# A change to a kernel

A Trainium2 kernel in raw Bass. Each change is traced through the code before it is run; then its result is given, and at the end why.

## The inputs

From the reference program:

~~~python
kernel_name = 'mk_gps_d1_gnn_r8_ea4e23'
~~~

The reference program's inputs, by name, type and shape:

~~~text
x: float32 [12500, 256]
src: int32 [212500]
dst: int32 [212500]
edge_weight: float32 [212500]
L0_gnn_weight: float32 [256, 256]
L0_mix_Wqkv: float32 [768, 256]
L0_mix_ln1_g: float32 [256]
L0_mix_ln1_b: float32 [256]
L0_mix_W1: float32 [256, 256]
L0_mix_b1: float32 [256]
L0_mix_W2: float32 [256, 256]
L0_mix_b2: float32 [256]
L0_mix_ln2_g: float32 [256]
L0_mix_ln2_b: float32 [256]
L0_ffn_attention_mask: float32 [8, 1, 1, 512]
L0_ffn_wr: float32 [256, 1]
L0_ffn_br: float32 [1]
L0_ffn_w1: float32 [256, 1024]
L0_ffn_b1: float32 [1024]
L0_ffn_w2: float32 [1024, 256]
L0_ffn_b2: float32 [256]
~~~

## The kernel

This version passes the check below. Parts that the changes do not touch are left out, as marked.

~~~python
import concourse.bass as bass
from concourse import mybir
from contextlib import ExitStack
import numpy as np
N, C, E, HEADS, HID, NQKV = 12500, 256, 212500, 8, 1024, 768
P = 128
CC = C // P
NT = (N + P - 1) // P
LASTROWS = N - (NT - 1) * P
KEEP = max(1, int(0.5 * N)) - 1
FP = -(-KEEP // (2 * P))
EPS_LN, EPS_ATTN = 1e-5, 1e-6
T = 13
SBE = T * P
NSB = -(-E // SBE)
EPAD = NSB * SBE
ETAIL = E - (NSB - 1) * SBE
PC = 7
S = 2 * PC
# ... lines 20 to 23 left out
GS = 256
GP = GS // 2
RW = C + 2
RG = 8
NGMAX = (EPAD + NSB * NT + NT * (GS - 1)) // GS
NGROUPS = 1 + NGMAX + RG + 1
GJ = -(-NGROUPS // P)
# ... lines 31 to 35 left out
G = 7
# ... lines 37 to 40 left out
def gps_layer_kernel(nc, x, src, dst, edge_weight, gnn_w, wqkv, ln1_g, ln1_b, w1, b1, w2, b2,
                     ln2_g, ln2_b, wr, br, fw1, fb1, fw2, fb2, out):
    F32, BF16, F16, I32, U32 = (mybir.dt.float32, mybir.dt.bfloat16, mybir.dt.float16, mybir.dt.int32,
                                mybir.dt.uint32)
    ALU, ACT, AX = mybir.AluOpType, mybir.ActivationFunctionType, mybir.AxisListType
    ds = bass.ds
    SIGN = -2147483648
# ... lines 48 to 58 left out
    with ExitStack() as ctx:
        def sb(name, shape, dt=F32):
            return ctx.enter_context(nc.sbuf_tensor(name, shape, dt))
        def sem(name):
            return ctx.enter_context(nc.semaphore(name))
        acc = sb("acc", [P, NT * C])
# ... lines 65 to 74 left out
        br_c = sb("br_c", [P, 1])
        ident = sb("ident", [P, P])
        ident_b = sb("ident_b", [P, P], BF16)
        before = sb("before", [P, P], BF16)
        ones_b = sb("ones_b", [P, P], BF16)
# ... lines 80 to 82 left out
        one = sb("one", [P, 1])
        cols = sb("cols", [P, P])
# ... lines 85 to 87 left out
        rowbuf = sb("rowbuf", [P, 2 * S, RW])
        node = sb("node", [P, 12 * C])
        mb = sb("mainbuf", [P, 5824])
# ... lines 91 to 100 left out
        firstb = sb("firstb", [P, NSB], I32)
        stats = sb("stats", [P, G, 6])
        mvs = sb("mvs", [P, G, 2])
        newt = sb("newt", [P, 3, 8])
# ... lines 105 to 107 left out
        tk = sb("tk", [P, 8])
        tki = tk[:, :].bitcast(I32)
        spare = sb("spare", [P, 1])
# ... lines 111 to 117 stand in the diff
        gcol = sb("gcol", [P, 1])
        pbc = sb("pbc", [P, 1])
        real = sb("real", [P, 1])
        def part(at, *shape, of=acc):
            n = int(np.prod(shape))
            ap = of[:, at:at + n]
            if len(shape) == 1:
                return ap
            if len(shape) == 2:
                return ap.rearrange("p (a b) -> p a b", a=shape[0])
            return ap.rearrange("p (a b c) -> p a b c", a=shape[0], b=shape[1])
        def half(at, n, of, dt=BF16):
# ... lines 130 to 147 left out
        at = 6 * SBE + SBE // 2
# ... lines 149 to 178 left out
        rowflat = rowbuf[:, :, :].rearrange("p a b -> p (a b)")
# ... lines 180 to 197 left out
        qTm, xnb, xb, x1, x1T, hT = (part(2 * C * k, 2, C, of=node) for k in range(6))
        sums = part(0, KB, 2 * C, of=node)
        ohw = part(0, 2, BT * P, of=mb)
        gb_row = mb[0:1, 1024:1024 + GJ * P].bitcast(I32)
        vec2 = part(2048, 2, C, of=mb)
        FB2, WR = range(2)
        wts, idx, place, rstd = (part(2560 + k * NT, NT, of=mb) for k in range(4))
        mv = part(2560 + 4 * NT, NT, 2, of=mb)
# ... lines 206 to 213 stand in the diff
        wsel, wmask = part(4880, 2, 2, of=mb), part(4884, 2, of=mb)
        LT = NT // G
        lots = half(0, 2 * LT * P, mb).rearrange("p (k t e) -> p k t e", k=2, t=LT)
        spots = half(10752, 2 * FP * NT, acc).rearrange("p (j t) -> p j t", t=NT)
# ... lines 218 to 227 stand in the diff
        fhT = rowflat[:, 0:2 * 8 * 2 * P].rearrange("p (s m r) -> p s m r", s=2, m=HID // P)
        ps = ctx.enter_context(nc.psum_tensor("ps", [P, 8, 512], F32))
# ... lines 230 to 234 left out
        (padset, src_in, dst_in, ew_in, wraw_in, iotas, consts, dstep, pstep) = (sem(n) for n in (
            "padset", "src_in", "dst_in", "ew_in", "wraw_in", "iotas", "consts", "dstep", "pstep"))
        (raw_ready, tab_mm, tab_read, viol_ready, viol_mm, flag_ready) = (sem(n) for n in (
            "raw_ready", "tab_mm", "tab_read", "viol_ready", "viol_mm", "flag_ready"))
        (browr_ready, brow_out, wmix_out, wmix_in, tabs_done) = (sem(n) for n in (
            "browr_ready", "brow_out", "wmix_out", "wmix_in", "tabs_done"))
        browb_in = [sem(f"browb_in{k}") for k in range(QD)]
        (ohT_ready, ht_mm, scan_done, pairs_ready, tri_mm, bias_ready, rts_ready, prod_made, slot_mm) = (
            sem(n) for n in ("ohT_ready", "ht_mm", "scan_done", "pairs_ready", "tri_mm", "bias_ready", "rts_ready",
                             "prod_made", "slot_mm"))
        (slotr_ready, slot_tr, slots_done, g_ready, cs_mm, d_ready, delta_mm, first_ready, first_mm) = (
            sem(n) for n in ("slotr_ready", "slot_tr", "slots_done", "g_ready", "cs_mm", "d_ready", "delta_mm",
                             "first_ready", "first_mm"))
        (meta_ready, gb_ready, gb_out, gb_in, del_ready) = (sem(n) for n in (
            "meta_ready", "gb_ready", "gb_out", "gb_in", "del_ready"))
        cleared, cleared_first, clear_ok = sem("cleared"), sem("cleared_first"), sem("clear_ok")
        xg_in = [sem(f"xg_in{s}") for s in range(2)]
        xg_out = [sem(f"xg_out{s}") for s in range(2)]
        xn_out = [sem(f"xn_out{s}") for s in range(2)]
        (xn_ready, tr_mm, xnT_ready, sup_mm, sup_ready, rest_ready, spl_done) = (sem(n) for n in (
            "xn_ready", "tr_mm", "xnT_ready", "sup_mm", "sup_ready", "rest_ready", "spl_done"))
        (ohs_ready, rhs_ready, perm_mm, w_ready, drel_ready, loc_ready, drelT_mm, drw_ready, g_made, pos_mm,
         pos_read, pos_ready, ohtA_ready, ohtB_ready, exp_mm, row_ready, meta_out, ds_out) = (sem(n) for n in (
# ... lines 258 to 260 left out
        win_in = [sem(f"win_in{k}") for k in range(2)]
        drw_out = [sem(f"drw_out{k}") for k in range(2)]
        drb_in = [sem(f"drb_in{k}") for k in range(2)]
        scat = [sem(f"scattered{k}") for k in range(2)]
        dsg_ready, gath, gadd = sem("dsg_ready"), sem("gathered"), sem("gadd")
        xnTb_in = [sem(f"xnTb_in{u}") for u in range(2)]
        (q_mm, kv_mm, elu_a, elu_v, kv_acc, kvb_ready) = (sem(n) for n in (
            "q_mm", "kv_mm", "elu_parts", "elu_done", "kv_acc", "kvb_ready"))
        q_out = [sem(f"q_out{k}") for k in range(2)]
        (qT_in, xnb_in, x_in, t_mm, x1_ready, x1T_mm, x1T_ready, h_mm, h_ready, y_mm, mix_done) = (sem(n) for n in (
            "qT_in", "xnb_in", "x_in", "t_mm", "x1_ready", "x1T_mm", "x1T_ready", "h_mm", "h_ready", "y_mm",
            "mix_done"))
# ... lines 273 to 279 stand in the diff
        (x3T_mm, x3T_ready, fh_mm, fh_ready, fy_mm, o_ready) = (sem(n) for n in (
            "x3T_mm", "x3T_ready", "fh_mm", "fh_ready", "fy_mm", "o_ready"))
# ... lines 282 to 288 stand in the diff
        base_in = [sem(f"base_in{s}") for s in range(2)]
        EXP0, ROW0, LEFT0, MIX0, X10, H0, NORM0 = PC, 2, 2, 2, 2, 2, NG
        ELUA0, ELUV0, KVACC0, QOUT0 = 10, 6, 2, 16
# ... lines 292 to 298 stand in the diff
        block = ctx.enter_context(nc.Block())
        tiles_of = lambda d: d.rearrange("(t p) c -> t p c", p=P)
        lanes = lambda d: d.rearrange("t p c -> p t c")
        def clear(eng, table, i, done):
            at = eng.value_load(table[0:1, ds(i, 1)], min_val=0, max_val=(NGROUPS - 1) * GS)
            eng.dma_start(rows_d[ds(at, GS), :].rearrange("(p k) f -> p (k f)", p=P), zrow[:, :]).then_inc(done, 16)
        def blocks_of_main(eng, step, chain=None, mixed=0, attention=True):
            if attention:
                with eng.Fori(0, NA // 2) as h:
# ... lines 308 to 314 left out
            turns = (NA - 5) // 4
# ... lines 316 to 338 left out
        def _(sp):
# ... lines 340 to 349 left out
            for k, (a, n) in enumerate(((wqkv, 6), (w1, 2), (w2, 2))):
                at = (0, 6, 8)[k]
                sp.dma_start(wraw[:, at:at + n, :], a.rearrange("(k p) c -> p k c", p=P)).then_inc(wraw_in, 16)
# ... lines 353 to 505 left out
            sp.dma_start(gb_row[0:1, :], row(gb_d)).then_inc(gb_in, 16)
            for k, v in enumerate((fb2, wr.rearrange("a b -> (a b)"))):
                sp.dma_start(vec2[:, k, :], v.partition_broadcast(P)).then_inc(w2_in, 16)
            for k in range(2):
                sp.wait_ge(scat[k], 16 * PC * (NSB // 2))
            steps = sp.value_load(meta[0:1, 1:2], min_val=1, max_val=NGMAX // RG + 1)
            with sp.Fori(0, steps) as i:
                for k in range(KB):
                    sp.wait_ge(grp_mm, RG * i + 2 * k + 2)
                    sp.dma_start(rowbuf[:, k * BT:(k + 1) * BT, :].rearrange("p (g k) f -> p g (k f)", g=2),
                                 rows_d[ds((RG * i + 2 * k + 1) * GS, 2 * GS), :].rearrange(
                                     "(g p k) f -> p g (k f)", g=2, p=P)).then_inc(r_in[k], 16)
            sp.wait_ge(perm_mm, NSB)
            sp.wait_ge(rhs_ready, NSB)
# ... lines 520 to 529 stand in the diff
                        base_out[s], 16)
                    sp.dma_start(out[(NT - 1) * P:N, :], rows_[0:LASTROWS, G - 1, :]).then_inc(base_out[s], 16)
                else:
                    sp.dma_start(lanes(tiles_of(out[0:(NT - 1) * P, :])[ds(G * g, G)]), rows_).then_inc(base_out[s], 16)
            with sp.Fori(0, NG // 2 - 1) as i:
# ... lines 535 to 539 left out
        def _(pool):
# ... lines 541 to 551 left out
            g.memset(ones_b[:, :], 1.0).then_inc(iotas, 1)
# ... lines 553 to 559 left out
            with pool.Fori(0, NG // 2) as i:
                chain.enter(i, 2 * G * 2)
                for n in range(2 * G):
# ... lines 563 to 568 left out
                    pool.sem_inc(passed, 1)
                    g_link(g.tensor_copy(mid, r))
                    g.tensor_tensor(lo, r, mid, ALU.subtract).then_inc(spl_done, 1)
# ... lines 572 to 575 left out
            chain.wait()
# ... lines 577 to 584 left out
            def step(h, k, att=None, last_att=False, mix=None, front=False, mid=False, back=False):
# ... lines 586 to 592 left out
                pool.sem_inc(passed, 1)
                with pool.If(wide > 0):
# ... lines 595 to 598 left out
                    pool.sem_inc(passed, 1)
                    for s in range(S):
# ... lines 601 to 604 left out
                        pool.sem_inc(passed, 1)
                        g.tensor_tensor(r, g3[:, 0:C], g3[:, C:2 * C], ALU.add).then_inc(gadd, 1)
                        pool.wait_ge(gadd, 2 * (S * i + s) + 1)
                        pool.sem_inc(passed, 1)
                        g.tensor_tensor(r, r, g3[:, 2 * C:3 * C], ALU.add).then_inc(gadd, 1)
                        pool.wait_ge(gadd, 2 * (S * i + s) + 2)
                        pool.sem_inc(passed, 1)
                for c in range(PC):
                    pool.wait_ge(row_ready, ROW0 + PC * i + c + 1)
                    pool.sem_inc(passed, 1)
# ... lines 615 to 620 left out
                    if c == 0 and back:
                        pool.wait_ge(x_in, 32 * (mix - 1))
                        pool.sem_inc(passed, 1)
                        g.tensor_tensor(xb, xb, vec[:, LN2B:LN2B + 1, :].to_broadcast([P, 2, C]),
# ... lines 625 to 627 left out
            with pool.Fori(1, NA // 2) as h:
                for k in range(2):
                    step(h, k)
# ... lines 631 to 650 stand in the diff
                        at = pool.value_load(gb_row[0:1, ds(group + 1, 1)], min_val=0, max_val=(NT - 1) * C)
                        pool.wait_ge(sums_ready, SUM0 + KB * i + k + 1)
# ... lines 653 to 662 stand in the diff
                if after:
                    pool.wait_ge(x3T_mm, i - 1)
                pool.sem_inc(passed, 1)
                for u in range(2):
                    g.indirect_dma_start(xc[s][:, u, :], None, rows_d[0:NT * P, :],
                                         bass.IndirectOffsetOnAxis(xid[:, s, u:u + 1], 0)).then_inc(xc_in[s], 16)
            def base_fetch(i, s):
                pool.wait_ge(idu_ready, i + 1)
                pool.sem_inc(passed, 1)
                for u in range(2):
                    g.indirect_dma_start(base[:, s, u * C:(u + 1) * C], None, out,
                                         bass.IndirectOffsetOnAxis(idu[:, s, u:u + 1], 0)).then_inc(base_in[s], 16)
            def rows_out(i, s):
                pool.wait_ge(o_ready, 2 * (i + 1))
                pool.sem_inc(passed, 1)
# ... lines 678 to 700 left out
        def _(pe):
            mm, tp = nc.tensor.matmul, nc.tensor.transpose
# ... lines 703 to 960 left out
            steps = pe.value_load(meta[0:1, 1:2], min_val=1, max_val=NGMAX // RG + 1)
            with pe.Fori(0, steps) as i:
                for k in range(KB):
                    pe.wait_ge(r_in[k], 16 * (i + 1))
                    pe.wait_ge(sums_ready, KB * i + k + 1)
                    for h in range(2):
                        grp = RG * i + 2 * k + h
                        for t in range(2):
                            pe.wait_ge(ohw_ready, 2 * grp + t + 1)
                            s = 2 * h + t
# ... lines 971 to 988 stand in the diff
                              start=i == 0, stop=i == NT - 1)
                last.then_inc(cnt_mm, 1)
            pe.wait_ge(fw_in, 32)
            def served_transpose(i, s, turn):
                pe.wait_ge(xc_in[s], 32 * (turn + 1))
                pe.wait_ge(x3T_ready, i + 1)
                for c in range(CC):
                    for u in range(2):
                        last = tp(ps[:, 0, (2 * c + u) * P:(2 * c + u + 1) * P], xc[s][:, u, c * P:(c + 1) * P],
# ... lines 998 to 1030 left out
        def _(act):
            A = nc.scalar.activation
# ... lines 1033 to 1041 left out
            act.sem_inc(stat_done, STAT0)
            wq = [wqkvT[:, 0, 0:512], wqkvT[:, 0, 512:768], wqkvT[:, 1, 0:512], wqkvT[:, 1, 512:768],
                  wmixs[:, 0:CC * C], wmixs[:, CC * C:2 * CC * C]]
            for job, o in enumerate(wq):
# ... lines 1046 to 1053 left out
                A(o, ps[:, job % 8, 0:o.shape[1]], ACT.Copy).then_inc(tab_read, 1)
# ... lines 1055 to 1064 left out
            def normalise(i, s):
                act.wait_ge(norm_ready, 2 * i + s + 1)
                for t in range(G):
                    A(x_g[s][:, t, :], x_g[s][:, t, :], ACT.Identity, scale=rs[:, t:t + 1],
                      bias=nb[:, t:t + 1]).then_inc(xn_ready, 1)
# ... lines 1070 to 1082 left out
            def ranks(j, par):
                act.wait_ge(bias_ready, j + 1)
                act.wait_ge(prod_made, QD * (j + 1))
                for k in range(QD):
                    A(rts[:, par, k, :], buf[:, k * P:(k + 1) * P], ACT.Identity,
                      bias=small[:, 3, k:k + 1]).then_inc(rts_ready, 1)
# ... lines 1089 to 1121 left out
            def evict(i, k, c):
                act.wait_ge(exp_mm, EXP0 + PC * i + c + 1)
                A(rowbuf[:, S * k + 2 * c:S * k + 2 * c + 2, 0:C],
                  ps[:, MSG + (k + c) % 2, :].rearrange("p (t c) -> p t c", t=2), ACT.Copy).then_inc(row_ready, 1)
            def elu_parts(n, u):
                act.wait_ge(elu_v, 3 * n + 3)
                act.wait_ge(q_mm, n + 1)
                A(eq[:, u, :], ps[:, QPS, u * C:(u + 1) * C], ACT.Exp).then_inc(elu_a, 1)
                A(rq[:, u, :], ps[:, QPS, u * C:(u + 1) * C], ACT.Relu).then_inc(elu_a, 1)
                act.wait_ge(kv_mm, n + 1)
                A(ek[:, u, :], ps[:, KVPS + u, 0:C], ACT.Exp).then_inc(elu_a, 1)
                A(rk[:, u, :], ps[:, KVPS + u, 0:C], ACT.Relu).then_inc(elu_a, 1)
# ... lines 1134 to 1136 left out
            def step(h, k, att=None, last_att=False, mix=None, front=False, mid=False, back=False):
# ... lines 1138 to 1143 left out
                A(rowbuf[:, S * k:S * (k + 1), C:RW], wl[:, k, :, 0:2], ACT.Copy).then_inc(meta_out, 1)
                A(dslot[:, k, :], wl[:, k, :, 2], ACT.Copy).then_inc(ds_out, 1)
# ... lines 1146 to 1149 left out
                if mid:
                    act.wait_ge(x1T_mm, mix)
                    A(x1T.rearrange("p c r -> p (c r)"), ps[:, XTPS, :], ACT.Copy).then_inc(x1T_ready, 1)
# ... lines 1153 to 1159 left out
                if mid:
                    act.wait_ge(h_mm, mix)
                    for m in range(CC):
                        A(hT[:, m, :], ps[:, HPS, m * C:(m + 1) * C], ACT.Gelu,
                          bias=b1_c[:, m:m + 1]).then_inc(h_ready, 1)
# ... lines 1165 to 1169 left out
                if front:
                    act.wait_ge(norm_ready, NORM0 + mix + 1)
                    for u in range(2):
                        A(x1[:, u, :], y2[:, u, :], ACT.Identity, scale=rs[:, FRONT + u:FRONT + u + 1],
                          bias=nb[:, FRONT + u:FRONT + u + 1]).then_inc(x1_ready, 1)
                if front and not mid:
                    A(spare[:, :], one[:, :], ACT.Gelu).then_inc(passed, 1)
# ... lines 1177 to 1182 left out
            def served_copy(i, s):
                act.wait_ge(x3T_mm, i + 1)
                A(x3T[:, s, :], ps[:, 0, :], ACT.Copy).then_inc(x3T_ready, 1)
            def hidden(i, s):
                for m in range(HID // P):
                    act.wait_ge(fh_mm, 8 * i + m + 1)
                    A(fhT[:, s, m, :], ps[:, 2 + m % 2, 0:C], ACT.Gelu_apprx_tanh,
                      bias=fb1_c[:, m:m + 1]).then_inc(fh_ready, 1)
            act.wait_ge(mix_done, MIX0 + 2 * NA)
            steps = act.value_load(meta[0:1, 1:2], min_val=1, max_val=NGMAX // RG + 1)
# ... lines 1193 to 1224 stand in the diff
                    act.wait_ge(x3_out[s], 8 * (n - s))
# ... lines 1226 to 1232 stand in the diff
                    A(x3[s][:, t * C:(t + 1) * C], acc[:, ds(n * GC + t * C, C)], ACT.Identity,
                      scale=twice[:, ds(G * n + t, 1)], bias=minus[:, ds(G * n + t, 1)]).then_inc(rows_ready, 1)
            act.wait_ge(norm_set, 4)
            for s in range(2):
                tail_rows(s, s, first=True)
            with act.Fori(1, NG // 2) as i:
                for s in range(2):
                    tail_rows(2 * i + s, s)
            act.wait_ge(grp_mm, GRP0 + RG * steps)
# ... lines 1242 to 1254 left out
        def _(dve):
# ... lines 1256 to 1267 left out
            v.memset(rsrc[96:P, pad].bitcast(I32), NT * P - 1).then_inc(padset, 1)
            v.memset(rdst[96:P, pad].bitcast(I32), 0).then_inc(padset, 1)
            v.memset(rew[96:P, pad], 0.0).then_inc(padset, 1)
            dve.wait_ge(iotas, 8)
            v.tensor_scalar(ident[:, :], cols[:, :], lane[:, 0:1], None, ALU.is_equal).then_inc(consts, 1)
            v.tensor_scalar(ident_b[:, :], cols[:, :], lane[:, 0:1], None, ALU.is_equal).then_inc(consts, 1)
            v.tensor_scalar(ident_h, cols[:, :], lane[:, 0:1], None, ALU.is_equal).then_inc(consts, 1)
            v.tensor_scalar(before[:, :], cols[:, :], lane[:, 0:1], None, ALU.is_gt).then_inc(consts, 1)
            v.tensor_scalar(tri, cols[:, :], lane[:, 0:1], None, ALU.is_gt).then_inc(consts, 1)
            v.tensor_scalar(maskc[:, NT - 1:NT], lane[:, 0:1], float(LASTROWS), None, ALU.is_lt).then_inc(consts, 1)
            v_link(v.memset(onecol, 0.0))
            v.memset(onecol[:, P - 1:P], 1.0).then_inc(consts, 1)
            v.memset(one[:, :], 1.0).then_inc(passed, 1)
            v.tensor_scalar(notlast[:, :], lane[:, :], float(NSB - 1), None, ALU.is_lt).then_inc(passed, 1)
# ... lines 1282 to 1285 left out
            v.sem_inc(t_read, TREAD0)
            dve.wait_ge(src_in, 48)
            si = rsrc.bitcast(I32)
            v.tensor_scalar(fbkt.bitcast(I32), si, 7, None, ALU.logical_shift_right).then_inc(raw_ready, 1)
            dve.wait_ge(raw_ready, 1)
            v.tensor_copy(fbkt, fbkt.bitcast(I32)).then_inc(raw_ready, 1)
            v.tensor_scalar(floc.bitcast(I32), si, P - 1, None, ALU.bitwise_and).then_inc(raw_ready, 1)
# ... lines 1293 to 1295 left out
            v.tensor_copy(floc, floc.bitcast(I32)).then_inc(raw_ready, 1)
            dve.wait_ge(dst_in, 48)
            di = rdst.bitcast(I32)
            v.tensor_tensor(fdrel, di, di[:, 0:1].to_broadcast([P, SBE]), ALU.subtract).then_inc(raw_ready, 1)
# ... lines 1300 to 1377 left out
            for k in range(3):
                b_, r_ = b2_parts[32 * k:32 * k + 1, :], vec[32 * k:32 * k + 1, B2, :]
# ... lines 1380 to 1573 left out
            def second_norm(m, part):
# ... lines 1575 to 1584 left out
                chain.wait()
# ... lines 1586 to 1635 left out
            places(0, 0)
            dve.wait_ge(w_in, 16 * 6)
# ... lines 1638 to 1649 stand in the diff
            v_link(v.tensor_scalar(turn_of, turn_of, float(NT), None, ALU.min))
            v_link(v.tensor_tensor_scan(turn_q, turn_one, turn_of, 0.0, ALU.add, ALU.min))
            chain.inc(v.tensor_scalar(turn_of, turn_q, 1.0, float(NT), ALU.is_lt, ALU.mult))
            v_link(v.tensor_scalar(turn_one, turn_q, float(NT), None, ALU.is_ge))
            chain.inc(v.tensor_reduce(tk[0:1, 7:8], turn_one, AX.X, ALU.add))
            chain.inc(v.scalar_tensor_tensor(turn_row, turn_q, -1.0, turn_of, ALU.add, ALU.add))
            chain.wait()
            v_link(v.tensor_scalar(tki[0:1, 6:7], tk[0:1, 7:8], -1.0, float(NTURN + 1), ALU.mult, ALU.add))
            v.sem_inc(norm_set, 1)
            with dve.Fori(0, steps) as i:
                for k in range(KB):
                    dve.wait_ge(r_in[k], 16 * (i + 1))
                    dve.wait_ge(grp_mm, RG * i + 2 * k + 6)
                    for s in range(BT):
                        r = BT * k + s
                        v.tensor_scalar(ohw[:, k % 2, s * P:(s + 1) * P], cols[:, :], rowbuf[:, r, C + 1:C + 2],
# ... lines 1666 to 1692 stand in the diff
                chain.inc(v.tensor_scalar(wmask[:, u:u + 1], lane[:, 0:1], float(KEEP - (2 * FP - 2 + u) * P), None,
                                          ALU.is_lt))
            wm, pen = scr[:, 0:NT], scr[:, NT:2 * NT]
# ... lines 1696 to 1744 stand in the diff
            take, other = ohb[:, 2, 0:NT], scr[:, 0:NT]
            v_link(v.tensor_copy(take, a))
# ... lines 1747 to 1754 stand in the diff
            pI, dI, rI = (scr[:, k * NT:(k + 1) * NT].bitcast(I32) for k in range(3))
            dv, md = scr[:, 3 * NT:4 * NT], idx
            v_link(v.tensor_copy(pI, place[:, :]))
            chain.inc(v.tensor_scalar(dI, pI, 7, None, ALU.logical_shift_right))
# ... lines 1759 to 1765 stand in the diff
            v.tensor_tensor(marks[:, 1, :, :], spots, tile_b.unsqueeze(1).to_broadcast([P, 2 * FP, NT]),
# ... lines 1767 to 1776 stand in the diff
                v.tensor_copy(xid[:, s, :], idl[:, 2 * s:2 * s + 2]).then_inc(xid_ready, 1)
            def numbers(i, s):
                dve.wait_ge(fo_free, i + 1)
# ... lines 1780 to 1786 stand in the diff
                v_link(v.tensor_tensor(fy[:, s, :].rearrange("p (u c) -> p u c", u=2),
                                       ps[:, 4 + s, :].rearrange("p (u c) -> p u c", u=2),
                                       vec2[:, FB2:FB2 + 1, :].to_broadcast([P, 2, C]), ALU.add))
                dve.wait_ge(base_in[s], 32 * (turn + 1))
                for u in range(2):
                    q = slice(u * C, (u + 1) * C)
                    v.scalar_tensor_tensor(fo[:, s, q], fy[:, s, q], wsel[:, s, u:u + 1], base[:, s, q],
                                           ALU.mult, ALU.add).then_inc(o_ready, 1)
# ... lines 1795 to 1801 stand in the diff
                numbers(2 * i + 2, 0)
                came(2 * i + 2, 0, i + 1)
                ffn_out(2 * i + 1, 1, i)
            chain.leave(FP // 2)
            v_link(v.tensor_tensor(wsel[:, 0, :], wsel[:, 0, :], wmask, ALU.mult))
            ffn_out(FP - 1, 0, FP // 2)
class Chain:
    def __init__(self, eng, sem):
        self.eng, self.sem, self.n, self.i = eng, sem, 0, None
    def inc(self, ins):
        ins.then_inc(self.sem, 1)
        self.n += 1
    def enter(self, i, per):
        self.before, self.n, self.i, self.per = self.n, 0, i, per
    def leave(self, count):
        assert self.n == self.per, (self.n, self.per)
        self.n, self.i = self.before + count * self.per, None
    def wait(self):
        at = self.n if self.i is None else self.before + self.i * self.per + self.n
        self.eng.wait_ge(self.sem, at)
    def link(self, ins):
        self.inc(ins)
        self.wait()
# ... lines 1825 to 1842 left out
~~~

## The check

Each version is built for the chip and then run in the instruction-level simulator with its race detector on. The run must end, and the outputs must be finite and agree with the reference within bounds. A version can fail by a data race, a semaphore race, a deadlock, NaN or inf, wrong values, a read of memory that it has not written, or a refusal by the build. The simulator fills memory that was never written with NaN and refuses most reads of bytes that still belong to an earlier tile.

## Change 1, to the kernel above

~~~diff
--- before.py
+++ after.py
@@ -111,7 +111,7 @@
         idu = sb("idu", [P, 2, 2], U32)
         cands = sb("cands", [P, 4, 3])
         candi = cands[:, :, :].bitcast(I32)
-        cntb = sb("cntb", [P, 3], BF16)
+        cntb = sb("cntb", [P, 8], BF16)
         small = sb("small", [P, 4, 4])
         d0f = sb("d0f", [P, 1])
         notlast = sb("notlast", [P, 1])
@@ -206,8 +206,9 @@
         scr = part(2560 + 6 * NT, 4 * NT, of=mb)
         ohb = half(2560 + 10 * NT, 4 * NT, mb).rearrange("p (k n) -> p k n", k=4)
         newt_t = part(2560 + 12 * NT, 3, NT, of=mb)
-        bits = part(2560 + 15 * NT, 16, 6, of=mb).bitcast(I32)
-        hits = part(4200, 3, NT, of=mb)
+        hits = rowflat[:, 3612:3612 + 7 * NT].rearrange("p (k n) -> p k n", k=7)
+        thr, over, steps7 = (part(5786 + 7 * k, 7, of=mb) for k in range(3))
+        thr_i, steps_i, found = thr.bitcast(I32), steps7.bitcast(I32), mb[:, 5807:5808].bitcast(I32)
         minus, twice, tile_b = part(4500, NT, of=mb), part(4600, NT, of=mb), half(4700, NT, mb)
         idl = mb[:, 4760:4760 + 2 * FP + 4].bitcast(U32)
         lid = part(4820, 2 * FP, of=mb)
@@ -218,10 +219,11 @@
         marks = half(5376, 4 * FP * NT, acc).rearrange("p (a j t) -> p a j t", a=2, t=NT)
         xid = posu[:, 0:4].rearrange("p (s u) -> p s u", s=2)
         x3 = [node[:, 0:GC], tabs[:, 2 * CC * HID:2 * CC * HID + GC]]
-        NTURN = NGMAX // RG + 1 + NT
+        NST = NGMAX // RG + 1
+        NTURN = NST + NT
         turn_of, turn_q, turn_one = (mb[0:1, 4900 + k * NTURN:4900 + (k + 1) * NTURN] for k in range(3))
         turn_row = mb[0:1, 4900 + 3 * NTURN:4900 + 4 * NTURN].bitcast(I32)
-        prod, dump = part(2048, C, of=node), part(2304, C, of=node)
+        dump_v, dump_a = part(0, 8, C, of=node), part(2304, C, of=node)
         sum1, mean_n, sum2 = part(4500, NT, of=mb), part(4600, NT, of=mb), newt_t[:, 2, :]
         x3T, fo, base, fy = (part(4 * C * k, 2, 2 * C) for k in range(4))
         xc = [part(16 * C + s * 2 * RW, 2, RW) for s in range(2)]
@@ -273,7 +275,7 @@
         fw_in, w_in, w2_in, t_read, xnb_read, xb_ready, y_left = (sem(n) for n in (
             "fw_in", "w_in", "w2_in", "t_read", "xnb_read", "xb_ready", "y_left"))
         rows_left, norm_ready = sem("rows_left"), sem("norm_ready")
-        passed, bits_ready = sem("passed"), sem("bits_ready")
+        passed = sem("passed")
         r_in = [sem(f"rows_in{k}") for k in range(KB)]
         (ohw_ready, grp_mm, acc_done, cnt_ready, cnt_mm) = (sem(n) for n in (
             "ohw_ready", "grp_mm", "acc_done", "cnt_ready", "cnt_mm"))
@@ -282,7 +284,7 @@
         sums_ready = sem("sums_ready")
         (rows_ready, norm_set, xid_ready, idu_ready, fo_out, fo_free) = (sem(n) for n in (
             "rows_ready", "norm_set", "xid_ready", "idu_ready", "fo_out", "fo_free"))
-        prod_ready, stat_done = sem("prod_ready"), sem("stat_done")
+        stat_done = sem("stat_done")
         x3_out = [sem(f"x3_out{s}") for s in range(2)]
         base_out = [sem(f"base_out{s}") for s in range(2)]
         xc_in = [sem(f"xc_in{s}") for s in range(2)]
@@ -292,7 +294,7 @@
         XNT0, SUP0, SPL0, RTS0, SLOT0, HT0 = 2, 2, 2, QD, QD, 2
         GRP0, SUM0, ACC0 = 2 * KB, KB, 2 * KB
         XT0, FH0 = 1, 2
-        TREAD0, FO0, STAT0 = 2, 2, 4
+        TREAD0, FO0, STAT0 = 2, 2, 3
         TAB = 6 + 16
         NA = NT // 2
         FRONT, BACK = 0, 2
@@ -520,10 +522,10 @@
             sp.dma_start(fw1_s, fw1.rearrange("(k p) c -> p k c", p=P)).then_inc(fw_in, 16)
             sp.dma_start(fw2_s, fw2.rearrange("(k p) c -> p k c", p=P)).then_inc(fw_in, 16)
             def tail_store(g, s, last=False):
-                sp.wait_ge(rows_ready, (2 * G + 1) * g + G + 1)
+                sp.wait_ge(rows_ready, 2 * G * g + G)
                 sp.dma_start(lanes(tiles_of(rows_d[0:NT * P, :])[ds(G * g, G)]), rowbuf[:, s * G:(s + 1) * G, :]).then_inc(
                     x3_out[s], 16)
-                sp.wait_ge(rows_ready, (2 * G + 1) * (g + 1))
+                sp.wait_ge(rows_ready, 2 * G * (g + 1))
                 rows_ = x3[s].rearrange("p (t c) -> p t c", t=G)
                 if last:
                     sp.dma_start(lanes(tiles_of(out[(NT - G) * P:(NT - 1) * P, :])), rows_[:, 0:G - 1, :]).then_inc(
@@ -631,20 +633,9 @@
             blocks_of_main(pool, step, attention=False)
             pool.sem_inc(acc_done, ACC0)
             pool.wait_ge(gb_in, 16)
-            g.iota(bits[:, :, :], [[2, 16], [0, 6]], base=0, channel_multiplier=0).then_inc(bits_ready, 1)
             pool.wait_ge(mix_done, MIX0 + 2 * NA)
             steps = pool.value_load(meta[0:1, 1:2], min_val=1, max_val=NGMAX // RG + 1)
-            pool.wait_ge(w2_in, 32)
-            pool.wait_ge(norm_set, 1)
-            turns = pool.value_load(tki[0:1, 6:7], min_val=2, max_val=NTURN)
-            def router(i):
-                c = pool.value_load(turn_row[0:1, ds(i, 1)], min_val=0, max_val=NT - 1)
-                pool.wait_ge(stat_done, 4 * i + STAT0)
-                pool.sem_inc(passed, 1)
-                g.tensor_tensor(prod, acc[:, ds(c * C, C)], vec2[:, WR, :], ALU.mult).then_inc(prod_ready, 1)
             with pool.Fori(0, steps) as i:
-                pool.wait_ge(acc_done, ACC0 + RG * i)
-                router(i)
                 for k in range(KB):
                     for h in range(2):
                         group = RG * i + 2 * k + h
@@ -653,10 +644,6 @@
                         pool.wait_ge(acc_done, ACC0 + group)
                         g.tensor_tensor(acc[:, ds(at, C)], acc[:, ds(at, C)], sums[:, k, h * C:(h + 1) * C],
                                         ALU.add).then_inc(acc_done, 1)
-            pool.wait_ge(acc_done, ACC0 + RG * steps)
-            pool.sem_inc(passed, 1)
-            with pool.Fori(steps, turns) as i:
-                router(i)
             pool.sem_inc(fo_free, FO0)
             def x_fetch(i, s, after=True):
                 pool.wait_ge(xid_ready, i + 1)
@@ -971,18 +958,18 @@
                             last = mm(ps[:, GRP + k, h * C:(h + 1) * C], ohw[:, k % 2, s * P:(s + 1) * P],
                                       rowbuf[:, BT * k + s, 0:C], start=t == 0, stop=t == 1)
                         last.then_inc(grp_mm, 1)
-            with pe.Fori(0, 16) as i:
+            with pe.Fori(0, 12) as i:
                 pe.wait_ge(cnt_ready, i + 1)
-                mm(ps[:, 0, 0:3], ones_b[:, :], cntb[:, :], start=True, stop=True).then_inc(cnt_mm, 1)
-            pe.wait_ge(cnt_ready, 17)
+                mm(ps[:, 0, 0:8], ones_b[:, :], cntb[:, :], start=True, stop=True).then_inc(cnt_mm, 1)
+            pe.wait_ge(cnt_ready, 13)
             mm(ps[:, 0, 0:NT], ones_b[:, :], ohb[:, 0, 0:NT], start=True, stop=True)
             mm(ps[:, 1, 0:NT], ones_b[:, :], ohb[:, 1, 0:NT], start=True, stop=True)
             mm(ps[:, 2, 0:NT], before[:, :], ohb[:, 1, 0:NT], start=True, stop=True).then_inc(cnt_mm, 1)
-            pe.wait_ge(cnt_ready, 18)
+            pe.wait_ge(cnt_ready, 14)
             mm(ps[:, 3, 0:NT], ones_b[:, :], ohb[:, 2, 0:NT], start=True, stop=True)
             mm(ps[:, 3, NT:2 * NT], before[:, :], ohb[:, 2, 0:NT], start=True, stop=True).then_inc(cnt_mm, 1)
             for q in range(G):
-                pe.wait_ge(cnt_ready, 18 + 3 + q)
+                pe.wait_ge(cnt_ready, 14 + 3 + q)
                 for t in range(LT):
                     i = LT * q + t
                     last = mm(ps[:, 6, 0:4 * FP], lots[:, q % 2, t, :], marks.rearrange("p a j t -> p (a j) t")[:, :, i],
@@ -1193,32 +1180,27 @@
             act.wait_ge(norm_set, 1)
             turns = act.value_load(tki[0:1, 6:7], min_val=2, max_val=NTURN)
             def stat(i, c, k):
-                if k > 0 and k < 3:
-                    act.wait_ge(stat_done, 4 * i + STAT0 + k)
+                act.wait_ge(stat_done, 3 * i + STAT0 + k)
                 if k == 0:
-                    A(dump, acc[:, ds(c * C, C)], ACT.Copy, accum_out=sum1[:, ds(c, 1)]).then_inc(stat_done, 1)
+                    A(dump_a, acc[:, ds(c * C, C)], ACT.Copy, accum_out=sum1[:, ds(c, 1)]).then_inc(stat_done, 1)
                 if k == 1:
                     A(mean_n[:, ds(c, 1)], sum1[:, ds(c, 1)], ACT.Copy, scale=-1.0 / C).then_inc(stat_done, 1)
                 if k == 2:
-                    A(dump, acc[:, ds(c * C, C)], ACT.Square, bias=mean_n[:, ds(c, 1)],
+                    A(dump_a, acc[:, ds(c * C, C)], ACT.Square, bias=mean_n[:, ds(c, 1)],
                       accum_out=sum2[:, ds(c, 1)]).then_inc(stat_done, 1)
-                if k == 3:
-                    act.wait_ge(prod_ready, i + 1)
-                    A(prod, prod, ACT.Copy, accum_out=wts[:, ds(c, 1)]).then_inc(stat_done, 1)
             with act.Fori(0, steps) as i:
                 c = act.value_load(turn_row[0:1, ds(i, 1)], min_val=0, max_val=NT - 1)
                 for k in range(KB):
                     act.wait_ge(grp_mm, GRP0 + RG * i + 2 * k + 2)
                     act.wait_ge(acc_done, RG * i + 2 * k + 2)
                     A(sums[:, k, :], ps[:, GRP + k, :], ACT.Copy).then_inc(sums_ready, 1)
-                    if k == 0:
-                        act.wait_ge(acc_done, ACC0 + RG * i)
-                    stat(i, c, k)
+                    if k > 0:
+                        stat(i, c, k - 1)
             act.wait_ge(acc_done, ACC0 + RG * steps)
             act.sem_inc(passed, 1)
             with act.Fori(steps, turns) as i:
                 c = act.value_load(turn_row[0:1, ds(i, 1)], min_val=0, max_val=NT - 1)
-                for k in range(4):
+                for k in range(3):
                     stat(i, c, k)
             def tail_rows(n, s, first=False):
                 if not first:
@@ -1226,7 +1208,6 @@
                 for t in range(G):
                     A(rowbuf[:, s * G + t, 0:C], acc[:, ds(n * GC + t * C, C)], ACT.Identity,
                       scale=rstd[:, ds(G * n + t, 1)], bias=minus[:, ds(G * n + t, 1)]).then_inc(rows_ready, 1)
-                A(rowbuf[:, s * G:(s + 1) * G, C], wts[:, ds(G * n, G)], ACT.Copy).then_inc(rows_ready, 1)
                 if not first:
                     act.wait_ge(base_out[s], 8 * (n - s))
                 for t in range(G):
@@ -1638,12 +1619,13 @@
             blocks_of_main(dve, step, chain, MIXED)
             dve.wait_ge(exp_mm, EXP0 + PC * NSB)
             steps = dve.value_load(meta[0:1, 1:2], min_val=1, max_val=NGMAX // RG + 1)
-            NST = NGMAX // RG + 1
             dve.wait_ge(gb_in, 16)
             chain.inc(v.tensor_copy(tk[0:1, 7:8], meta[0:1, 1:2]))
             chain.inc(v.memset(turn_one, 1.0))
+            chain.inc(v.memset(turn_of[:, 0:1], 0.0))
             chain.inc(v.memset(turn_of[:, NST:NTURN], float(NT)))
-            v_link(v.tensor_copy(turn_of[:, 0:NST], gb_row[0:1, 1:1 + RG * NST].rearrange("a (i k) -> a i k", k=RG)[:, :, 0]))
+            v_link(v.tensor_copy(turn_of[:, 1:NST],
+                                 gb_row[0:1, 1:1 + RG * (NST - 1)].rearrange("a (i k) -> a i k", k=RG)[:, :, 0]))
             chain.inc(v.tensor_scalar(turn_of[:, 0:NST], turn_of[:, 0:NST], 1.0 / C, None, ALU.mult))
             v_link(v.tensor_scalar(turn_q[:, 0:NST], cols[0:1, 0:NST], tk[0:1, 7:8], float(NT), ALU.is_ge, ALU.mult))
             v_link(v.tensor_tensor(turn_of[:, 0:NST], turn_of[:, 0:NST], turn_q[:, 0:NST], ALU.add))
@@ -1666,27 +1648,27 @@
                                         rowbuf[:, r, C:C + 1], ALU.is_equal, ALU.mult).then_inc(ohw_ready, 1)
             dve.wait_ge(acc_done, ACC0 + RG * steps)
             dve.sem_inc(passed, 1)
-            dve.wait_ge(bits_ready, 1)
-            units = newt[:, :, :].rearrange("p a b -> p (a b)")[:, 0:6].bitcast(I32)
-            for k, unit in enumerate((1, 2, 3, 1, 3, 1)):
-                v_link(v.memset(units[:, k:k + 1], unit))
-            v_link(v.tensor_tensor(bits[:, :, :], units.unsqueeze(1).to_broadcast([P, 16, 6]), bits[:, :, :],
-                                   ALU.logical_shift_left))
             dve.wait_ge(w2_in, 32)
             turns = dve.value_load(tki[0:1, 6:7], min_val=2, max_val=NTURN)
-            dve.wait_ge(stat_done, 4 * turns + STAT0)
+            dve.wait_ge(stat_done, 3 * turns + STAT0)
             dve.sem_inc(passed, 1)
             chain.inc(v.tensor_scalar(mv[:, :, 0], mean_n, -1.0, None, ALU.mult))
             v_link(v.tensor_scalar(mv[:, :, 1], sum2, 1.0 / C, None, ALU.mult))
             inv_sqrt(mv[:, :, 1], rstd[:, :], newt_t[:, 0, :], newt_t[:, 1, :])
+            v.scalar_tensor_tensor(minus, mv[:, :, 0], -1.0, rstd[:, :], ALU.mult, ALU.mult).then_inc(norm_set, 1)
+            v.tensor_scalar(twice, rstd[:, :], 1.0, None, ALU.add).then_inc(norm_set, 1)
+            v.sem_inc(norm_set, 1)
+            for t in range(NT):
+                if t % 8 == 0:
+                    chain.wait()
+                chain.inc(v.tensor_tensor_reduce(dump_v[:, t % 8, :], acc[:, t * C:(t + 1) * C], vec2[:, WR, :], 1.0, 0.0,
+                                                 ALU.mult, ALU.add, wts[:, t:t + 1]))
+            chain.wait()
             v_link(v.tensor_reduce(tk[:, 5:6], vec2[:, WR, :], AX.X, ALU.add))
             v_link(v.tensor_scalar(scr[:, 0:NT], mv[:, :, 0], tk[:, 5:6], None, ALU.mult))
             v_link(v.tensor_tensor(wts[:, :], wts[:, :], scr[:, 0:NT], ALU.subtract))
             v_link(v.tensor_tensor(wts[:, :], wts[:, :], rstd[:, :], ALU.mult))
             v_link(v.tensor_scalar(wts[:, :], wts[:, :], br_c[:, 0:1], None, ALU.add))
-            v.scalar_tensor_tensor(minus, mv[:, :, 0], -1.0, rstd[:, :], ALU.mult, ALU.mult).then_inc(norm_set, 1)
-            v.tensor_scalar(twice, rstd[:, :], 1.0, None, ALU.add).then_inc(norm_set, 1)
-            v.sem_inc(norm_set, 1)
             chain.inc(v.tensor_copy(tile_b, cols[:, 0:NT]))
             chain.inc(v.memset(idl[:, 2 * FP:2 * FP + 4], 0))
             for u in range(2):
@@ -1696,49 +1678,40 @@
             v_link(v.tensor_scalar(pen, maskc[:, :], -1.0, 3.0e38, ALU.add, ALU.mult))
             v_link(v.tensor_tensor(wm, wts[:, :], maskc[:, :], ALU.mult))
             v_link(v.tensor_tensor(wm, wm, pen, ALU.add))
-            key, taken = tki[:, 0:1], tki[:, 1:2]
-            v_link(v.memset(key, 0))
-            def decode(c, sign, thr):
-                v_link(v.tensor_scalar(sign, c, 31, None, ALU.arith_shift_right))
-                v_link(v.tensor_scalar(sign, sign, -1, SIGN, ALU.bitwise_xor, ALU.bitwise_or))
-                v_link(v.tensor_tensor(thr, c, sign, ALU.bitwise_xor))
-            with dve.Fori(0, 16) as i:
-                chain.enter(i, 12)
-                pair = bits[:, ds(15 - i, 1), 0:3].rearrange("p a k -> p (a k)")
-                turn = bits[:, ds(15 - i, 1), 3:6].rearrange("p a k -> p (a k)")
-                v_link(v.tensor_tensor(candi[:, 0, :], key.to_broadcast([P, 3]), pair, ALU.bitwise_or))
-                decode(candi[:, 0, :], candi[:, 1, :], candi[:, 2, :])
-                for k in range(3):
-                    chain.inc(v.tensor_scalar(hits[:, k, :], wm, cands[:, 2, k:k + 1], None, ALU.is_ge))
-                chain.wait()
+            key = tki[:, 3:4]
+            def counted(r, n):
                 with nc.allow_low_precision("counts below 128"):
-                    v.tensor_reduce(cntb[:, :], hits, AX.X, ALU.add).then_inc(cnt_ready, 1)
-                dve.wait_ge(cnt_mm, i + 1)
-                v_link(v.tensor_scalar(candi[:, 3, :], ps[:, 0, 0:3], float(KEEP), -1.0, ALU.is_ge, ALU.mult))
-                v_link(v.tensor_tensor(candi[:, 3, :], candi[:, 3, :], turn, ALU.bitwise_and))
-                for k in range(3):
-                    v_link(v.tensor_tensor(key, key, candi[:, 3, k:k + 1], ALU.bitwise_xor))
-            chain.leave(16)
-            decode(key, taken, tki[:, 3:4])
+                    v.tensor_reduce(cntb[:, 0:n], hits[:, 0:n, :], AX.X, ALU.add).then_inc(cnt_ready, 1)
+                dve.wait_ge(cnt_mm, r + 1)
+            chain.inc(v.memset(cntb[:, :], 0.0))
+            chain.inc(v.tensor_copy(steps_i, cols[:, 1:8]))
+            v_link(v.tensor_scalar(hits[:, 0, :], wm, 0.0, None, ALU.is_ge))
+            counted(0, 1)
+            v_link(v.tensor_scalar(key, ps[:, 0, 0:1], float(KEEP), -1.0, ALU.is_ge, ALU.add))
+            for r in range(1, 12):
+                at, n = (31 - 3 * r, 7) if r < 11 else (0, 1)
+                v_link(v.scalar_tensor_tensor(thr_i[:, 0:n], steps_i[:, 0:n], at, key.to_broadcast([P, n]),
+                                              ALU.logical_shift_left, ALU.bitwise_xor))
+                v_link(v.tensor_tensor(hits[:, 0:n, :], wm.unsqueeze(1).to_broadcast([P, n, NT]),
+                                       thr[:, 0:n].unsqueeze(2).to_broadcast([P, n, NT]), ALU.is_ge))
+                counted(r, n)
+                v_link(v.tensor_scalar(over[:, 0:n], ps[:, 0, 0:n], float(KEEP), None, ALU.is_ge))
+                with nc.allow_low_precision("a count of at most seven, exact"):
+                    v_link(v.tensor_reduce(found, over[:, 0:n], AX.X, ALU.add))
+                v_link(v.scalar_tensor_tensor(key, found, at, key, ALU.logical_shift_left, ALU.bitwise_xor))
             gt, eqm = ohb[:, 0, 0:NT], ohb[:, 1, 0:NT]
             v_link(v.tensor_scalar(gt, wm, tk[:, 3:4], None, ALU.is_gt))
             v.tensor_scalar(eqm, wm, tk[:, 3:4], None, ALU.is_equal).then_inc(cnt_ready, 1)
-            dve.wait_ge(cnt_mm, 17)
+            dve.wait_ge(cnt_mm, 13)
             v_link(v.tensor_reduce(tk[:, 4:5], ps[:, 0, 0:NT], AX.X, ALU.add))
             v_link(v.tensor_scalar(tk[:, 4:5], tk[:, 4:5], -1.0, float(KEEP), ALU.mult, ALU.add))
-            def prefix(total, low, e0):
-                a, b_, d = scr[:, NT:2 * NT], scr[:, 2 * NT:3 * NT], 1
-                v_link(v.tensor_copy(e0, total))
-                v_link(v.tensor_copy(a, e0))
-                while d < NT:
-                    v_link(v.tensor_copy(b_[:, 0:d], a[:, 0:d]))
-                    v_link(v.tensor_tensor(b_[:, d:NT], a[:, d:NT], a[:, 0:NT - d], ALU.add))
-                    a, b_, d = b_, a, 2 * d
-                v_link(v.tensor_tensor(a, a, e0, ALU.subtract))
+            def prefix(total, low):
+                a = scr[:, NT:2 * NT]
+                v_link(v.tensor_tensor_scan(a, one[:, 0:1].to_broadcast([P, NT]), total, 0.0, ALU.mult, ALU.add))
+                v_link(v.tensor_tensor(a, a, total, ALU.subtract))
                 v_link(v.tensor_tensor(a, a, low, ALU.add))
-                return a, b_
-            e0 = scr[:, 3 * NT:4 * NT]
-            a, _ = prefix(ps[:, 1, 0:NT], ps[:, 2, 0:NT], e0)
+                return a, scr[:, 2 * NT:3 * NT]
+            a, _ = prefix(ps[:, 1, 0:NT], ps[:, 2, 0:NT])
             v_link(v.tensor_scalar(a, a, tk[:, 4:5], None, ALU.is_lt))
             v_link(v.tensor_tensor(a, a, eqm, ALU.mult))
             v_link(v.tensor_tensor(a, a, gt, ALU.add))
@@ -1747,8 +1720,8 @@
             v.sem_inc(cnt_ready, 1)
             v_link(v.tensor_scalar(other, a, -1.0, 1.0, ALU.mult, ALU.add))
             v_link(v.tensor_scalar(idx[:, :], cols[:, 0:NT], float(P), lane[:, 0:1], ALU.mult, ALU.add))
-            dve.wait_ge(cnt_mm, 18)
-            a, b_ = prefix(ps[:, 3, 0:NT], ps[:, 3, NT:2 * NT], e0)
+            dve.wait_ge(cnt_mm, 14)
+            a, b_ = prefix(ps[:, 3, 0:NT], ps[:, 3, NT:2 * NT])
             v_link(v.scalar_tensor_tensor(b_, a, -2.0, idx[:, :], ALU.mult, ALU.add))
             v_link(v.scalar_tensor_tensor(b_, b_, float(KEEP), other, ALU.add, ALU.mult))
             v_link(v.tensor_tensor(place[:, :], a, b_, ALU.add))
@@ -1759,7 +1732,7 @@
             v_link(v.tensor_scalar(rI, pI, P - 1, None, ALU.bitwise_and))
             chain.inc(v.tensor_copy(dv, dI))
             v_link(v.tensor_copy(md, rI))
-            dve.wait_ge(rows_ready, (2 * G + 1) * 8)
+            dve.wait_ge(rows_ready, 2 * G * 8)
             v_link(v.tensor_tensor(spots, dv.unsqueeze(1).to_broadcast([P, 2 * FP, NT]),
                                    cols[:, 0:2 * FP].unsqueeze(2).to_broadcast([P, 2 * FP, NT]), ALU.is_equal))
             v.tensor_scalar(marks[:, 0, :, :], spots, lane[:, 0:1], None, ALU.mult).then_inc(cnt_ready, 1)
@@ -1767,10 +1740,10 @@
                             ALU.mult).then_inc(cnt_ready, 1)
             for q in range(G):
                 if q > 1:
-                    dve.wait_ge(cnt_mm, 18 + q - 1)
+                    dve.wait_ge(cnt_mm, 14 + q - 1)
                 v.tensor_tensor(lots[:, q % 2, :, :], md[:, LT * q:LT * (q + 1)].unsqueeze(2).to_broadcast([P, LT, P]),
                                 cols[:, :].unsqueeze(1).to_broadcast([P, LT, P]), ALU.is_equal).then_inc(cnt_ready, 1)
-            dve.wait_ge(cnt_mm, 18 + G)
+            dve.wait_ge(cnt_mm, 14 + G)
             v_link(v.tensor_copy(lid, ps[:, 6, 0:2 * FP]))
             v_link(v.scalar_tensor_tensor(idl[:, 0:2 * FP], ps[:, 6, 2 * FP:4 * FP], float(P), lid, ALU.mult, ALU.add))
             for s in range(2):
@@ -1780,7 +1753,10 @@
                 v.tensor_copy(idu[:, s, :], idl[:, ds(2 * i, 2)]).then_inc(idu_ready, 1)
             def came(i, s, turn):
                 dve.wait_ge(xc_in[s], 32 * (turn + 1))
-                v_link(v.tensor_copy(wsel[:, s, :], xc[s][:, :, C]))
+                for u in range(2):
+                    chain.inc(v.tensor_tensor_reduce(dump_v[:, 2 * s + u, :], xc[s][:, u, 0:C], vec2[:, WR, :], 1.0, br_c[:, 0:1],
+                                                     ALU.mult, ALU.add, wsel[:, s, u:u + 1]))
+                chain.wait()
                 v.tensor_copy(xid[:, s, :], idl[:, ds(2 * i + 4, 2)]).then_inc(xid_ready, 1)
             def ffn_out(i, s, turn):
                 dve.wait_ge(fy_mm, i + 1)
@@ -1795,7 +1771,7 @@
             numbers(0, 0)
             came(0, 0, 0)
             with dve.Fori(0, FP // 2) as i:
-                chain.enter(i, 4)
+                chain.enter(i, 6)
                 numbers(2 * i + 1, 1)
                 came(2 * i + 1, 1, i)
                 ffn_out(2 * i, 0, i)
~~~

### Trace

1. Hunks in diff order.
- `cntb` grows from 3 to 8 columns of BF16.
- `bits` goes. `hits` moves to `rowflat[:, 3612:4298]`. `thr`, `over`, `steps7`, `found` take mainbuf columns 5786 to 5808.
- `NST` is hoisted. `prod`/`dump` become `dump_v` = node 0 to 2048 and `dump_a` = node 2304 to 2560.
- `bits_ready` and `prod_ready` go, and `STAT0` becomes 3.
- `tail_store` thresholds become 14g+7 and 14(g+1).
- Pool loses the iota and `router`.
- PE runs 12 count rounds of 8 columns, with later `cnt_ready` values 13, 14, 17+q.
- ACT `stat` has three stages, and `tail_rows` loses the column C copy.
- DVE shifts `turn_of` by one, moves the `norm_set` increments before a new `tensor_tensor_reduce` loop into `dump_v` and `wts`, and gets a radix-8 search and a scan in `prefix`.
- `came` computes `wsel` from `xc` with two reduces into `dump_v`, so the chain per trip goes from 4 to 6.

2. Sizes. NT=98, G=7, GC=1792, NSB=128, NGMAX=250526//256=978, NST=123, NTURN=221. `turn_row` ends at 4900+884=5784, below `thr` at 5786. `found` ends at 5808, below 5824. `hits` starts at row 14 of `rowbuf` (14*258=3612). The tail rows use rows 0 to 13, so they do not meet. The group phase used rows up to 15, but DVE passes `acc_done, ACC0 + RG * steps` first, which follows those matmuls. `fhT` covers 0 to 4096, but its writes follow `xc_in`, which follows `xid_ready`, issued after the search. These aliases close.

3. Does the turn shift let ACT read an unfinished accumulator tile? Turn i takes the tile of the first group of trip i-1. Smaller tiles are complete once 8(i-1) groups are added, meaning `acc_done` is 8+8(i-1)=8i. The first `stat` of trip i runs at k=1, after `acc_done` 8i+4. For i=1 that is 12, beyond the needed 8. For i=60 it is 484 against 480. Closed by `act.wait_ge(acc_done, RG * i + 2 * k + 2)`.

4. `stat_done`: the base is 3, and stage k waits for 3i+3+k and then increments. Trip 0 waits 3, 4, 5 and reaches 6, which is trip 1's first wait. DVE waits for 3*turns+3. The counts agree. `dump_a` is written only on ACT, with the self waits between its writes.

5. Search counts. DVE increments `cnt_ready` in rounds 0 to 11, giving 12. `eqm` makes 13, the `sem_inc` 14, and the two `marks` 16. `lots` q makes 17+q, which PE expects. `cnt_mm` values 13, 14, 14+7 match. `cntb` is memset under the chain before round 0, so columns n to 8 are initialised. The bits: r=1 shifts by 28, r=10 by 1, r=11 handles bit 0. A negative key starts at -1, and XOR gives ascending thresholds. This is consistent.

6. `tail_store`: ACT now makes 7 row increments and then 7 x3 increments per tail, so group 0 is ready at 7 and 14, and group 13 at 189 and 196. DVE's wait 112 is tail 8's boundary. Column C of the rows keeps older written bytes from the group loads, and `came` reads only `0:C`. Closed.

7. Chain in the final loop: `numbers` adds none, `came` adds 2 each, and `ffn_out` one link each. Two calls of each give 6, matching `chain.enter(i, 6)`.

8. Are the moved `norm_set` increments safe for what follows them? DVE has one from the `sem_inc` after `turn_row`. Then come `minus`, `twice` and the `sem_inc`, reaching 4. Only after these does DVE run:
`chain.inc(v.tensor_tensor_reduce(dump_v[:, t % 8, :], acc[...], ..., wts[:, t:t + 1]))` for t=0 to 97.
ACT runs `act.wait_ge(norm_set, 4)` and then `tail_rows(0, 0, first=True)`. After seven rowbuf writes it writes `x3[s][:, t * C:(t + 1) * C]`.

9. Addresses. `x3 = [node[:, 0:GC], ...]`, so x3[0] is node columns 0 to 1792. `dump_v` is `part(0, 8, C, of=node)`, columns 0 to 2048. Slot 0 (t=0, 8, ..., 96) is columns 0 to 256, exactly x3[0] row 0. Slot 6 is 1536 to 1792, its row 6. All seven rows are overlapped, on all 128 partitions.

10. Does any wait separate them? The DVE loop has only `chain.wait()`, which awaits DVE's own work. ACT's first tail has the `x3_out` and `base_out` waits skipped, as `first=True`. Its only gate is `norm_set` at 4, which precedes the DVE loop. In the old order `wts` came from Pool and ACT through a separate `prod`, and nothing on DVE wrote node there. The Trainium skill's overview says engines are independent and unsynchronised access to the same memory is a hazard. So ACT's writes of x3[0] and DVE's 98 dump writes are unordered. SP's store of `rows_` for group 0, issued at `rows_ready` 14, also reads those columns while DVE is still writing them.

11. Could the overlap be avoided in time? ACT needs seven earlier activations of 256 elements. DVE needs 98 reduces, so the dumps overlap several tails. The output rows of group 0 would even receive products instead of normalised rows.

12. Weighing. No printed operand shows a build refusal, and the semaphore counts close without a deadlock. The write-write conflict on node columns 0 to 1792 exists on every schedule, because no chain of waits joins the two engines there. Wrong output would be its consequence, but the race detector is forecast to report the conflict first.

Verdict before the run: it fails with a data race (chance of passing: 4 in 100).

### Result

The version failed with a data race.

~~~text
RaceCondition: Single-core race (core 0)
WRITE(node) without proper synchronization with prior op WRITE(node) which is DVE instruction #5945, but this WRITE is only synchronized with DVE instructions through #5944.
Prior Instruction I-17707 : DVE TENSOR_TENSOR_REDUCE wait:S[dstep]>=1822 out=[dt.float32@node_set:[[3072, 128], [1, 256]], dt.float32@mainbuf_set+2560:[[5824, 128], [1, 1]]] in=[dt.float32@acc_set:[[25088, 128], [1, 256]], dt.float32@mainbuf_set+2304:[[5824, 128], [1, 256]], 0, 1] isa_opcode=174 verify=True op_name=TENSOR_TENSOR_REDUCE rd1_en=True subdim=0 shape=CustomDveShape.TTSS imm2=0.0 row=1 perf_max=0 stateful=False 
Current Instruction I-14197 : ACT Activation out=[dt.float32@node_set:[[3072, 128], [1, 256]]] in=[dt.float32@acc_set:[[25088, 128], [1, 256]], dt.float32@mainbuf_set+4500:[[5824, 128], [1, 1]], dt.float32@mainbuf_set+4600:[[5824, 128], [1, 1]], 0] func=ActivationFunctionType.Identity  update:S[rows_ready]++1
~~~

## Trying a fix

Steps 8 to 10 found it: DVE I-17707 (#5945) is the reduce at t=0, writing `wts` at mainbuf+2560 and slot 0 of `dump_v`; ACT I-14197 is x3[0] row 0, synchronised only through #5944. `dump_v` must leave node columns 0 to 1792.

~~~diff
--- before.py
+++ after.py
@@ -224,5 +224,5 @@
         turn_of, turn_q, turn_one = (mb[0:1, 4900 + k * NTURN:4900 + (k + 1) * NTURN] for k in range(3))
         turn_row = mb[0:1, 4900 + 3 * NTURN:4900 + 4 * NTURN].bitcast(I32)
-        dump_v, dump_a = part(0, 8, C, of=node), part(2304, C, of=node)
+        dump_v, dump_a = part(2048, 4, C, of=node), part(2304, C, of=node)
         sum1, mean_n, sum2 = part(4500, NT, of=mb), part(4600, NT, of=mb), newt_t[:, 2, :]
         x3T, fo, base, fy = (part(4 * C * k, 2, 2 * C) for k in range(4))
@@ -1660,7 +1660,7 @@
             v.sem_inc(norm_set, 1)
             for t in range(NT):
-                if t % 8 == 0:
+                if t % 4 == 0:
                     chain.wait()
-                chain.inc(v.tensor_tensor_reduce(dump_v[:, t % 8, :], acc[:, t * C:(t + 1) * C], vec2[:, WR, :], 1.0, 0.0,
+                chain.inc(v.tensor_tensor_reduce(dump_v[:, t % 4, :], acc[:, t * C:(t + 1) * C], vec2[:, WR, :], 1.0, 0.0,
                                                  ALU.mult, ALU.add, wts[:, t:t + 1]))
             chain.wait()
~~~

Four slots fill node columns 2048 to 3072, past x3[0] and `sums`. They cover `dump_a`, but DVE has waited for `stat_done` at 3 * turns + STAT0, after ACT's last write there. The loop waits before each reuse of a slot, and `came` needs only slots 0 to 3; chain counts stay. The search, the scan and the changed `came` have not been reached yet and could hide a second fault, so passing is likely but not sure. Chance of passing: 82 in 100.

The patched version passed the check.

The run confirms that `part(2048, 4, C, of=node)` with `t % 4` removes the reported race and that the rest of change 1 passes with it; the patched version was not run on a chip. No run tested the search, the scan or `came` alone. The patch cures the fault and gives up four of eight dump slots, so `chain.wait()` comes every four reduces. Moving the `norm_set` increments behind the reduces would order the reported pair too, but `came` also writes `dump_v` slots 0 to 3, which in change 1 lie on `x3[0]`. Whether those writes come after SP's last store from `x3[0]` rests on left-out lines, and that variant was not run.

## Why change 1 failed

The deciding rule is the message's: two writes of the same bytes by different engines need an order, and a semaphore that reaches its count before a write does not order that write.

Before the change, `prod` and `dump` lay at node columns 2048 to 2560, beyond the 1792 columns of `x3[0]`, and the `wts` products were made on Pool and ACT before `stat_done` let DVE go on to the last three `norm_set` increments.

A chip would be exposed too. The Trainium skill's architecture overview calls unsynchronised access to the same memory a real hazard. Reduce products could replace the rows of `x3[0]` before SP stores them in `out`; this was not run.

The trace in hindsight. Steps 8 to 10 decided it, and they hold. Step 3 is wrong to say that turn i takes the tile of the first group of trip i-1: that tile's number goes into `turn_of` as a limit, and `turn_row` names a tile below it, or tile 97 while `turn_q` is 0. The counts of that step stand. Step 11's claims that the dumps overlap several tails and that group 0 receives products rest on a timing guess; the message shows one unordered pair. The patched version's pass settles, in the simulator, the doubts on the turn shift, the search, `stat_done` and `tail_store`. Step 10's further conflict, SP's store against the dumps, is not named by the message; the patched version lacks it, since its dumps start at column 2048.

To carry over. When work is moved behind a semaphore increment that releases another engine, list the bytes that it reads and writes, discarded scratch outputs included. Compare its writes with what the released engine reads or writes, and its reads with what that engine writes; an overlap needs some other order.
